# Pacing of the key and value prefetch at the start of the attention phase, and the place of the first attention-output split among the output-weight transposes

A Trainium2 kernel in raw Bass, reviewed for correctness before it was run.

## The reference

~~~python
import numpy as np
import jax
import jax.numpy as jnp
def _softmax(x, axis=-1):
    return jax.nn.softmax(x, axis=axis)
def _gelu(x):
    return jax.nn.gelu(x, approximate=True)
def _silu(x):
    return jax.nn.silu(x)
def _sigmoid(x):
    return jax.nn.sigmoid(x)
def _layernorm(x, axis=-1, eps=1e-05):
    m = jnp.mean(x, axis=axis, keepdims=True)
    v = jnp.var(x, axis=axis, keepdims=True)
    return (x - m) / jnp.sqrt(v + eps)
def _scatter_add(tgt, idx, src, axis=0):
    return tgt.at[idx].add(src)
def _segment_sum(src, seg, n):
    return jax.ops.segment_sum(src, seg, n)
kernel_name = 'mk_cond_resid_d2_seqx_r8_8d8e6d'
def setup_inputs(seed: int=0):
    np.random.seed(seed)
    _w = jnp.asarray
    def _rec_inputs():
        import jax
        import jax.numpy as jnp
        _rk = jax.random.key(seed)
        x = -7.109e-05 + 0.9999 * jax.random.normal(jax.random.fold_in(_rk, 1), (32, 32, 512), jnp.float32)
        _lenS = 32 - jax.random.randint(jax.random.fold_in(_rk, 7), (32,), 0, max(1, 32 // 4) + 1, jnp.int32)
        _lenS2 = 32 - jax.random.randint(jax.random.fold_in(_rk, 8), (32,), 0, max(1, 32 // 4) + 1, jnp.int32)
        itok_B_0_30 = jax.random.randint(jax.random.fold_in(_rk, 11), (32,), 0, 31, jnp.int32)
        itok_Bx16_0_63 = jax.random.randint(jax.random.fold_in(_rk, 12), (32, 16), 0, 64, jnp.int32)
        itok_B_207_1644 = jax.random.randint(jax.random.fold_in(_rk, 13), (32,), 207, 1645, jnp.int32)
        return (x, itok_B_0_30, itok_Bx16_0_63, itok_B_207_1644)
    x, itok_B_0_30, itok_Bx16_0_63, itok_B_207_1644 = _rec_inputs()
    def _L0_cond_setup():
        import jax, jax.numpy as jnp
        import numpy as np
        B, C, D, T, S = (64, 32, 32, 512, 32)
        key = jax.random.key(seed)
        k1, k2, k3 = jax.random.split(key, 3)
        x = jax.random.normal(k1, (B, C, T), dtype=jnp.float32)
        subjects = jax.random.randint(k2, (B,), 0, S, dtype=jnp.int64)
        weights = jax.random.normal(k3, (S, C, D), dtype=jnp.float32) * (1.0 / np.sqrt(C))
        return {'x': x, 'subjects': subjects, 'weights': weights}
    _L0_cond_all = _L0_cond_setup()
    _L0_cond_in = {k: v for k, v in _L0_cond_all.items() if k in ('weights',)}
    del _L0_cond_all
    def _L1_cond_setup():
        import jax, jax.numpy as jnp
        import numpy as np
        B, S, HID = (4, 128, 512)
        D, HQ, HK = (128, 32, 8)
        PAGES, PSIZE, NPP = (64, 32, 16)
        THETA = 10000.0
        EPS = 1e-06
        SCALE = 1.0 / float(np.sqrt(D))
        def _rmsnorm(t, w):
            var = jnp.mean(t * t, axis=-1, keepdims=True)
            return t * jax.lax.rsqrt(var + EPS) * w
        def _rope(t, pos):
            inv_freq = 1.0 / THETA ** (jnp.arange(0, D, 2, dtype=jnp.float32) / D)
            freqs = pos[..., None].astype(jnp.float32) * inv_freq
            cos = jnp.cos(freqs)[:, :, None, :]
            sin = jnp.sin(freqs)[:, :, None, :]
            t1, t2 = (t[..., :D // 2], t[..., D // 2:])
            return jnp.concatenate([t1 * cos - t2 * sin, t2 * cos + t1 * sin], axis=-1)
        key = jax.random.key(seed)
        ks = jax.random.split(key, 10)
        x = jax.random.normal(ks[0], (B, S, HID), jnp.float32)
        Wq = jax.random.normal(ks[1], (HQ * D, HID), jnp.float32) * 0.02
        Wk = jax.random.normal(ks[2], (HK * D, HID), jnp.float32) * 0.02
        Wv = jax.random.normal(ks[3], (HK * D, HID), jnp.float32) * 0.02
        Wo = jax.random.normal(ks[4], (HID, HQ * D), jnp.float32) * 0.02
        q_norm_w = jax.random.uniform(ks[5], (D,), jnp.float32)
        k_norm_w = jax.random.uniform(ks[6], (D,), jnp.float32)
        k_cache = jax.random.normal(ks[7], (PAGES, PSIZE, HK, D), jnp.float32)
        v_cache = jax.random.normal(ks[8], (PAGES, PSIZE, HK, D), jnp.float32)
        block_table = jnp.arange(B * NPP, dtype=jnp.int32).reshape(B, NPP)
        cache_seqlens = jax.random.randint(ks[9], (B,), 0, 475).astype(jnp.int32)
        return dict(x=x, Wq=Wq, Wk=Wk, Wv=Wv, Wo=Wo, q_norm_w=q_norm_w, k_norm_w=k_norm_w, k_cache=k_cache, v_cache=v_cache, block_table=block_table, cache_seqlens=cache_seqlens)
    _L1_cond_all = _L1_cond_setup()
    _L1_cond_in = {k: v for k, v in _L1_cond_all.items() if k in ('Wq', 'Wk', 'Wv', 'Wo', 'q_norm_w', 'k_norm_w', 'k_cache', 'v_cache')}
    del _L1_cond_all
    return {'x': x, 'itok_B_0_30': itok_B_0_30, 'itok_Bx16_0_63': itok_Bx16_0_63, 'itok_B_207_1644': itok_B_207_1644, 'L0_cond_weights': _L0_cond_in['weights'], 'L1_cond_Wq': _L1_cond_in['Wq'], 'L1_cond_Wk': _L1_cond_in['Wk'], 'L1_cond_Wv': _L1_cond_in['Wv'], 'L1_cond_Wo': _L1_cond_in['Wo'], 'L1_cond_q_norm_w': _L1_cond_in['q_norm_w'], 'L1_cond_k_norm_w': _L1_cond_in['k_norm_w'], 'L1_cond_k_cache': _L1_cond_in['k_cache'], 'L1_cond_v_cache': _L1_cond_in['v_cache']}
def reference(x, itok_B_0_30, itok_Bx16_0_63, itok_B_207_1644, L0_cond_weights, L1_cond_Wq, L1_cond_Wk, L1_cond_Wv, L1_cond_Wo, L1_cond_q_norm_w, L1_cond_k_norm_w, L1_cond_k_cache, L1_cond_v_cache):
    import jax
    import jax.numpy as jnp
    def _L0_cond_ref(x, subjects, weights):
        import jax, jax.numpy as jnp
        import numpy as np
        B, C, D, T, S = (64, 32, 32, 512, 32)
        w = weights[subjects]
        return jnp.einsum('bct,bcd->bdt', x, w)
    def _L1_cond_ref(x, Wq, Wk, Wv, Wo, q_norm_w, k_norm_w, k_cache, v_cache, block_table, cache_seqlens):
        import jax, jax.numpy as jnp
        import numpy as np
        B, S, HID = (4, 128, 512)
        D, HQ, HK = (128, 32, 8)
        PAGES, PSIZE, NPP = (64, 32, 16)
        THETA = 10000.0
        EPS = 1e-06
        SCALE = 1.0 / float(np.sqrt(D))
        def _rmsnorm(t, w):
            var = jnp.mean(t * t, axis=-1, keepdims=True)
            return t * jax.lax.rsqrt(var + EPS) * w
        def _rope(t, pos):
            inv_freq = 1.0 / THETA ** (jnp.arange(0, D, 2, dtype=jnp.float32) / D)
            freqs = pos[..., None].astype(jnp.float32) * inv_freq
            cos = jnp.cos(freqs)[:, :, None, :]
            sin = jnp.sin(freqs)[:, :, None, :]
            t1, t2 = (t[..., :D // 2], t[..., D // 2:])
            return jnp.concatenate([t1 * cos - t2 * sin, t2 * cos + t1 * sin], axis=-1)
        bsz, seqlen, _ = x.shape
        q = jnp.einsum('bsd,ed->bse', x, Wq).reshape(bsz, seqlen, HQ, D)
        k = jnp.einsum('bsd,ed->bse', x, Wk).reshape(bsz, seqlen, HK, D)
        v = jnp.einsum('bsd,ed->bse', x, Wv).reshape(bsz, seqlen, HK, D)
        q = _rmsnorm(q, q_norm_w)
        k = _rmsnorm(k, k_norm_w)
        pos = cache_seqlens[:, None] + jnp.arange(seqlen)[None, :]
        q = _rope(q, pos)
        k = _rope(k, pos)
        L = NPP * PSIZE
        kc = k_cache[block_table].reshape(bsz, L, HK, D)
        vc = v_cache[block_table].reshape(bsz, L, HK, D)
        k_all = jnp.concatenate([kc, k], axis=1)
        v_all = jnp.concatenate([vc, v], axis=1)
        valid_c = jnp.arange(L)[None, :] < cache_seqlens[:, None]
        valid = jnp.concatenate([valid_c, jnp.ones((bsz, seqlen), dtype=bool)], axis=1)
        rep = HQ // HK
        k_all = jnp.repeat(k_all, rep, axis=2)
        v_all = jnp.repeat(v_all, rep, axis=2)
        scores = jnp.einsum('bqhd,bkhd->bhqk', q, k_all) * SCALE
        scores = jnp.where(valid[:, None, None, :], scores, -1e+30)
        probs = jax.nn.softmax(scores, axis=-1)
        o = jnp.einsum('bhqk,bkhd->bqhd', probs, v_all)
        o = o.reshape(bsz, seqlen, HQ * D)
        return jnp.einsum('bse,de->bsd', o, Wo)
    x = x + _L0_cond_ref(x, itok_B_0_30, L0_cond_weights)
    x = x + _L1_cond_ref(x, L1_cond_Wq, L1_cond_Wk, L1_cond_Wv, L1_cond_Wo, L1_cond_q_norm_w, L1_cond_k_norm_w, L1_cond_k_cache, L1_cond_v_cache, itok_Bx16_0_63, itok_B_207_1644)
    return x
_drawn_inputs = setup_inputs
def setup_inputs(seed=0):
    import zlib
    import numpy as np
    out = dict(_drawn_inputs(seed))
    spreads = {}
    factors = {'L1_cond_Wk': 51.442,
     'L1_cond_Wv': 63.273,
     'L1_cond_q_norm_w': 3.514,
     'L1_cond_k_norm_w': 49.187,
     'L1_cond_k_cache': 8.0,
     'L1_cond_v_cache': 8.0}
    for name, (base, spread) in spreads.items():
        noise = np.random.default_rng([zlib.crc32(name.encode()), seed]).standard_normal(out[name].shape)
        drawn = base * np.exp(spread * noise) if base else spread * noise
        out[name] = jnp.asarray(drawn.astype(out[name].dtype))
    for name, factor in factors.items():
        out[name] = (out[name] * factor).astype(out[name].dtype)
    return out
~~~

## The kernel before

This version passed the check below.

Parts that the change does not touch are left out, as marked.

~~~python
from contextlib import ExitStack
import numpy as np
import concourse.bass as bass
from concourse import mybir
F32 = mybir.dt.float32
F32R = mybir.dt.float32r
F16 = mybir.dt.float16
I32 = mybir.dt.int32
ALU = mybir.AluOpType
ACT = mybir.ActivationFunctionType
SP_ENGINE = mybir.EngineType.SP
AX_X = mybir.AxisListType.X
P = 128
B, SEQ, HID = 32, 32, 512
D, HQ, HK = 128, 32, 8
REP = HQ // HK
PAGES, PSIZE, NPP = 64, 32, 16
L = NPP * PSIZE
KEYS = L + SEQ
SUBJECTS = 32
EPS = 1e-6
SCALE = 1.0 / float(np.sqrt(D))
MASKED = 1e30
HALF_D = D // 2
GB = P // SEQ
NG = B // GB
KC = HID // P
CH = 512
HPC = CH // D
SCALE_BITS = 14
P_SCALE = 2.0**SCALE_BITS
FLOOR_QK, FLOOR_V = 1e-12, 1e-25
BIGGEST = 1e38
SPLIT = 2 * PSIZE
BLK = HPC * SPLIT
NHALF = HK // HPC
NCH = L // P
TWO_PI = 2.0 * np.pi
# ... lines 39 to 41 left out
ROUND_MAGIC = 1.5 * 2.0**23
PI_BELOW = 3.1415925
def words(tile):
    return tile[:].bitcast(F32)
def build(nc, x, seq_idx, table, seqlens, l0_w, wq, wk, wv, wo, qw, kw, k_cache, v_cache,
          ident_d, key_pos_d, inv_freq_d, tok_pos_d, block_mask_d, out):
    persist = ExitStack()
    NKCH = PAGES // GB
    ROWS2 = 2 * P
    NWV = HK * D // ROWS2
    NSCAN = 2 * NKCH + NWV
    NSUM = NSCAN + NG
    NTOP = 4
    QS, KS, VS = 0, 1, 2
    def allocate(stack):
        def sb(name, shape, dt=F32):
            return stack.enter_context(nc.sbuf_tensor(name, shape, dt))
        def psum(name, shape):
            return stack.enter_context(nc.psum_tensor(name, shape, F32))
        return sb, psum
    def sem(name):
        return persist.enter_context(nc.semaphore(name))
    k_pages_t = nc.dram_tensor("k_pages_t", (PAGES, D, NHALF * BLK), F16).ap()
    k_new_t = nc.dram_tensor("k_new_t", (B, D, NHALF * BLK), F16).ap()
    q_t = nc.dram_tensor("q_t", (B, D, HK * BLK), F16).ap()
    v_pages = nc.dram_tensor("v_pages", (PAGES * PSIZE, HK * 2 * D), F16).ap()
    v_new = nc.dram_tensor("v_new", (B, SEQ, HK, 2 * D), F16).ap()
    o_t = nc.dram_tensor("o_t", (B, NHALF, D, HPC * P), F32).ap()
    sb, _ = allocate(persist)
    ident = sb("ident", [P, P])
    x0 = sb("x0", [P, NG, HID])
    page_ids = sb("page_ids", [1, B * NPP], I32)
    v_row = sb("v_row", [P, B * NCH], I32)
    bound = sb("bound", [P, 3])
    power = sb("power", [P, 3])
# ... lines 77 to 96 left out
    cos_t = sb("cos_t", [P, NG, HALF_D])
    page_f = sb("page_f", [P, B * NPP])
    table_all = sb("table_all", [P, B * NPP], I32)
    w_gath = sb("w_gath", [P, NG, SEQ])
    w_diag = sb("w_diag", [P, NG, GB, SEQ])
    tok_pos = sb("tok_pos", [P, 1])
    block_mask = sb("block_mask", [P, GB])
    page_of = sb("page_of", [P, B * NCH])
    subj_all = sb("subj_all", [P, B], I32)
    w_rows = sb("w_rows", [P, NG], I32)
# ... lines 107 to 117 left out
    NCN = 3
# ... lines 119 to 129 left out
    NPJ = 3
# ... lines 131 to 139 left out
    NST = 6
# ... lines 141 to 149 left out
    for i in range(2):
        kt.append(sb(f"kt{i}", [P, NPP + 1, NHALF * BLK], F16))
        qt.append(sb(f"qt{i}", [P, HK, BLK], F16))
    vs = [sb(f"vs{i}", [P, NCH, HK, 2, D], F16) for i in range(2)]
    NPR = 2 * HPC
    probs = sb("probs", [P, NPR // 2, 2 * KEYS])
# ... lines 156 to 158 left out
    NPT = 3
    pt_hi = [sb(f"pt_hi{i}", [P, NCH, P], F16) for i in range(NPT)]
    pt_lo = [sb(f"pt_lo{i}", [P, NCH, P], F16) for i in range(NPT)]
    ptn = [sb(f"ptn{i}", [4 * SEQ, 2, P], F16) for i in range(2)]
    o_norm = [sb(f"o_norm{i}", [P, HPC, D]) for i in range(2)]
    o_stage = [sb(f"o_stage{i}", [P, HPC * P]) for i in range(2)]
    ps_s = [psum(f"ps_s{i}", [P, 1024]) for i in range(2)]
    NTB, NOB = 3, 1
# ... lines 167 to 178 left out
    WOH, NWO = 4, 3
    LAST = HQ // WOH - 1
    reused = ExitStack()
    sb2, _ = allocate(reused)
    wo_nat = {(LAST - 2 + k) % NWO: sb2(f"wo_nat{k}", [P, KC, WOH * D]) for k in range(NWO)}
    reused.close()
    os_hi.append(sb("os_hi1", [P, HQ // NHALF, GB, SEQ], F32R))
    os_lo.append(sb("os_lo1", [P, HQ // NHALF, GB, SEQ], F32R))
    NWB = 6
    ps_w = [psum(f"ps_w{i}", [P, CH]) for i in range(NWB)]
    ps_y = [psum(f"ps_y{i}", [P, HID]) for i in range(2)]
    phase3.close()
    d_const, d_tok, d_x, d_gath = sem("d_const"), sem("d_tok"), sem("d_x"), sem("d_gath")
    d_w = [sem(f"d_w{i}") for i in range(2)]
    d_c = [sem(f"d_c{i}") for i in range(NCN)]
    d_cst = [sem(f"d_cst{i}") for i in range(2)]
    a_scan, a_xsum, a_nsum, v_tops, v_scale = (sem(n) for n in ("a_scan", "a_xsum", "a_nsum", "v_tops", "v_scale"))
    t_top, v_diag2, t_bcast = sem("t_top"), sem("v_diag2"), sem("t_bcast")
    a_vchi, v_vclo, v_vrow = sem("a_vchi"), sem("v_vclo"), sem("v_vrow")
    d_st = [sem(f"d_st{i}") for i in range(NST)]
    v_rows, v_chain = sem("v_rows"), sem("v_chain")
    v_ang, a_sin, v_rope, v_diag = sem("v_ang"), sem("a_sin"), sem("v_rope"), sem("v_diag")
    t_l0, v_x0 = sem("t_l0"), sem("v_x0")
    t_tr, a_trhi, v_trlo = sem("t_tr"), sem("a_trhi"), sem("v_trlo")
    t_proj, a_proj, v_proj = sem("t_proj"), sem("a_proj"), sem("v_proj")
    v_eps, a_root = sem("v_eps"), sem("a_root")
    p_rot, v_roped = sem("p_rot"), sem("v_roped")
    t_rt, a_rthi, v_rtlo = sem("t_rt"), sem("a_rthi"), sem("v_rtlo")
    d_const2 = sem("d_const2")
    d_kt = [sem(f"d_kt{i}") for i in range(2)]
    d_qt = [sem(f"d_qt{i}") for i in range(2)]
    d_vs = [sem(f"d_vs{i}") for i in range(2)]
    d_vn = [sem(f"d_vn{i}") for i in range(2)]
    d_ost = [sem(f"d_ost{i}") for i in range(2)]
    t_qk, v_max, a_exp = sem("t_qk"), sem("v_max"), sem("a_exp")
    v_mask, p_zero = sem("v_mask"), sem("p_zero")
    t_t, a_thi, v_tlo = sem("t_t"), sem("a_thi"), sem("v_tlo")
    t_tn, a_tnhi, v_tnlo = sem("t_tn"), sem("a_tnhi"), sem("v_tnlo")
    t_pv, t_pvn = sem("t_pv"), sem("t_pvn")
    v_rec, v_on, t_to, a_ost = sem("v_rec"), sem("v_on"), sem("t_to"), sem("a_ost")
    d_wo = [sem(f"d_wo{i}") for i in range(NWO)]
    d_of = [sem(f"d_of{i}") for i in range(2)]
    d_out = [sem(f"d_out{i}") for i in range(2)]
    t_w, a_whi, v_wlo = sem("t_w"), sem("a_whi"), sem("v_wlo")
    a_oshi, v_oslo, t_y, v_res = sem("a_oshi"), sem("v_oslo"), sem("t_y"), sem("v_res")
    chunks = [("q", wq, c) for c in range(HK)] + [("k", wk, 0), ("k", wk, 1), ("v", wv, 0), ("v", wv, 1)]
    units = [(c, g) for c in range(len(chunks)) for g in range(NG)]
    NU = len(units)
    NN = NG * (HK + NHALF)
    passes = ([("scan", n) for n in range(NSCAN)] + [("k", n) for n in range(NKCH)]
              + [("v", n) for n in range(NKCH)])
    pass_no = {t: n for n, t in enumerate(passes)}
    tasks = [("tr", "w", 0, kc) for kc in range(KC)]
    for g in range(NG + 1):
        if g < NG:
            tasks.append(("l0", g))
        if g >= 1:
            tasks.append(("tr", "x", g - 1, 0))
    PER_UNIT = {u: [] for u in range(NU)}
    for n in range(NSCAN):
        PER_UNIT[2 + n].append(("scan", n))
    TOPS0 = 3 + NSCAN
    for n, t in enumerate((("tops",), ("top_row",), ("scales",))):
        PER_UNIT[TOPS0 + 2 * n].append(t)
    for h in range(2):
        PER_UNIT[TOPS0 + 6 + 2 * h].append(("k_table", h))
    K0 = TOPS0 + 7
    V0, V1 = 70, NU - 3
    for n in range(NKCH * NHALF):
        PER_UNIT[K0 + n * (V0 - K0) // (NKCH * NHALF)].append(("tr", "k", n // NHALF, n % NHALF))
    for n in range(NKCH):
        PER_UNIT[V0 + n * (V1 - V0) // NKCH].append(("vc", n))
    PREFETCH = NU - 10
    for u in range(NU):
        early = [("norm", u - 1)] if 1 <= u <= NN else []
        late = [("normed", t[1]) for t in early]
        if 2 <= u <= NN + 1:
            late.append(("add", u - 2))
        if 3 <= u <= NN + 2:
            late.append(("post", u - 3))
        tasks += early
        if u >= NN:
            tasks += late
        tasks.append(("proj", u))
        c, g = units[u]
        if c + 1 < len(chunks) and g % 2 == 0:
            tasks.append(("tr", "w", c + 1, g // 2))
        tasks += [t for t in PER_UNIT[u] if t[0] == "tr"]
        if u < NN:
            tasks.append(("root", u))
            tasks += late
        tasks += [t for t in PER_UNIT[u] if t[0] != "tr"]
    jobs = [t for t in tasks if t[0] == "tr"]
    job_no = {t[1:]: n for n, t in enumerate(jobs)}
    NHB = B * NHALF
    NP2 = B * HK
    STEPS = NP2 + 2
    def at(i, place):
        n, rest = divmod(i - place, HPC)
        return n if rest == 0 and 0 <= n < NHB else None
    TO, TN, WN, ON = HPC + 1, 2, 3, HPC
    tjobs = []
    for i in range(STEPS):
        if i < NP2:
            tjobs.append(("t", i))
        if at(i, TO) is not None:
            tjobs.append(("to", at(i, TO)))
        if at(i, TN) is not None:
            tjobs.append(("tn", at(i, TN)))
    tjob_no = {t: n for n, t in enumerate(tjobs)}
    def at_pair(i):
        return (0, L - SEQ)[i % 2]
    def at_old(i):
        return (0, L)[i % 2]
    def at_new(i):
        return (L, L - SEQ)[i % 2]
    def probs_of(i):
        return probs[:, (i % NPR) // 2, (i % 2) * KEYS:(i % 2 + 1) * KEYS]
    def evacuated(eng, n):
        if n < 0:
            return
        kind, i = tjobs[n]
        if kind == "t":
            eng.wait_ge(v_tlo, i + 1)
        elif kind == "tn":
            eng.wait_ge(v_tnlo, i + 1)
        else:
            eng.wait_ge(a_ost, i + 1)
    def all_stored(eng):
        for i in range(NST):
            eng.wait_ge(d_st[i], 16 * (NU // NST))
        for i in range(2):
            eng.wait_ge(d_cst[i], 16 * NKCH)
    def add_residual(dve, g):
        dve.wait_ge(t_y, NHALF * (g + 1))
        if g >= 2:
            dve.wait_ge(d_out[g % 2], 16 * (g // 2))
        dve.tensor_tensor(result[g % 2][:], ps_y[g % 2][:], x0[:, g, :], ALU.add).then_inc(v_res, 1)
    def k_staged(ch):
        return c_stage[ch % 2][:].rearrange("p (a h s f) -> p a h s f", a=GB, h=NHALF, s=2)
    def v_staged(ch):
        return c_stage[ch % 2][:].rearrange("p (j s d) -> p j s d", j=HK, s=2)
    OS_AT = (WOH, WOH * LAST - 1)
    HEADS = HQ // NHALF
    def by_head(tile):
        return tile[:].rearrange("p b (h t) -> p h b t", t=SEQ)
    with persist, nc.Block() as block:
        @block.sync
        def _(sp):
            def load_x(h):
                tiles = slice(h * NG // 2, (h + 1) * NG // 2)
                sp.dma_start(x0[:, tiles, :], x.rearrange("(g a) c t -> (a c) g t", a=GB)[:, tiles, :]).then_inc(d_x, 16)
            for dst, src in ((subj_all, seq_idx), (seq_all, seqlens)):
                sp.dma_start(dst[:], src.rearrange("(a b) -> a b", a=1).to_broadcast((P, B))).then_inc(d_tok, 16)
            sp.dma_start(tok_pos[:], tok_pos_d).then_inc(d_tok, 16)
            sp.dma_start(inv_freq[:], inv_freq_d.to_broadcast((P, HALF_D))).then_inc(d_tok, 16)
            load_x(0)
            sp.dma_start(block_mask[:], block_mask_d).then_inc(d_const, 16)
            sp.dma_start(ident[:], ident_d).then_inc(d_const, 16)
            sp.dma_start(norm_q[:], qw.rearrange("(a d) -> a d", a=1).to_broadcast((P, D))).then_inc(d_const, 16)
            sp.dma_start(norm_k[:], kw.rearrange("(a d) -> a d", a=1).to_broadcast((P, D))).then_inc(d_const, 16)
            sp.dma_start(table_all[:], table.rearrange("(a b) n -> a (b n)", a=1).to_broadcast((P, B * NPP))
                         ).then_inc(d_const, 16)
            def load_w(c):
                _, w, k = chunks[c]
                if c >= 2:
                    sp.wait_ge(t_tr, job_no[("w", c - 2, KC - 1)] + 1)
                sp.dma_start(w_nat[c % 2][:], w[k * CH:(k + 1) * CH, :].rearrange("(j p) h -> p j h", p=P)
                             ).then_inc(d_w[c % 2], 16)
            def load_c(n):
                what, ch = passes[n]
                if what == "scan" and ch >= 2 * NKCH:
                    r0 = ROWS2 * (ch - 2 * NKCH)
                    src = wv[r0:r0 + ROWS2, :].rearrange("(p a) h -> p (a h)", a=2)
                else:
                    cache = v_cache if what == "v" or what == "scan" and ch >= NKCH else k_cache
                    ch %= NKCH
                    src = cache[GB * ch:GB * (ch + 1)].rearrange("a t h d -> (a t) (h d)")
                sp.dma_start(c_nat[n % NCN][:], src).then_inc(d_c[n % NCN], 16)
            def load_keys(b):
                s = b % 2
                if b >= 2:
                    sp.wait_ge(t_qk, HK * (b - 1))
                sp.dma_start(qt[s][:].rearrange("p j f -> p (j f)"), q_t[b]).then_inc(d_qt[s], 16)
                sp.dma_start(kt[s][:, NPP, :], k_new_t[b]).then_inc(d_kt[s], 16)
                _, pages = nc.values_load_multi_w_load_instructions(
                    page_ids[0:1, b * NPP:(b + 1) * NPP], engines=[SP_ENGINE], min_val=0, max_val=PAGES - 1,
                    skip_runtime_bounds_check_because="page_ids is clamped to the pages on the vector engine")
                for pg, page in enumerate(pages):
                    sp.dma_start(kt[s][:, pg, :], k_pages_t[bass.ds(page, 1)].rearrange("a d f -> (a d) f")
                                 ).then_inc(d_kt[s], 16)
            def load_new_v(b):
                s = b % 2
                if b >= 2:
                    sp.wait_ge(t_pvn, NHALF * (b - 1))
                for j in range(4):
                    sp.dma_start(vn[s][SEQ * j:SEQ * (j + 1), :, j % 2],
                                 v_new[b].rearrange("t (m j) f -> j t m f", j=2)[j % 2]).then_inc(d_vn[s], 16)
            load_w(0)
            load_x(1)
            sp.wait_ge(d_gath, 16 * NG)
            load_w(1)
            sp.dma_start(key_pos[:], key_pos_d.to_broadcast((P, L))).then_inc(d_const2, 16)
            for n in range(NCN):
                load_c(n)
            for t in tasks:
                if t == ("proj", PREFETCH):
                    for i in range(NST):
                        sp.wait_ge(d_st[i], 16 * len(range(i, NN, NST)))
                    for i in range(2):
                        sp.wait_ge(d_cst[i], 16 * NKCH // 2)
                    sp.wait_ge(v_rope, 4)
                    sp.wait_ge(v_vrow, 1)
                    load_keys(0)
                if t[:2] == ("tr", "k") and t[3] == NHALF - 1:
                    ch = t[2]
                    sp.wait_ge(v_trlo, job_no[t[1:]] + 1)
                    sp.dma_start(k_pages_t[GB * ch:GB * (ch + 1)].rearrange("a d f -> d a f"),
                                 c_stage[ch % 2][:].rearrange("p (a f) -> p a f", a=GB)
                                 ).then_inc(d_cst[ch % 2], 16)
                    load_c(pass_no["k", ch] + NCN)
                if t[0] == "vc":
                    ch = t[1]
                    sp.wait_ge(v_vclo, ch + 1)
                    sp.dma_start(v_pages[P * ch:P * (ch + 1)], c_stage[ch % 2][:]).then_inc(d_cst[ch % 2], 16)
                    if ch + NCN < NKCH:
                        load_c(pass_no["v", ch] + NCN)
                if t[0] == "scan":
                    sp.wait_ge(a_scan, t[1] + 1)
                    load_c(t[1] + NCN)
                if t[0] == "proj":
                    c, g = units[t[1]]
                    if g == 0 and c + 2 < len(chunks):
                        load_w(c + 2)
                if t[0] == "proj" and t[1] >= NN:
                    u = t[1]
                    c, g = units[u]
                    sp.wait_ge(v_proj, u + 1)
                    k = HPC * chunks[c][2]
                    sp.dma_start(v_new[GB * g:GB * (g + 1), :, k:k + HPC].rearrange("b t j f -> (b t) (j f)"),
                                 stage[u % NST][:]).then_inc(d_st[u % NST], 16)
                if t[0] == "post":
                    u = t[1]
                    c, g = units[u]
                    kind, _, k = chunks[c]
                    sp.wait_ge(v_rtlo, u + 1)
                    dst = (q_t if kind == "q" else k_new_t)[GB * g:GB * (g + 1), :, k * BLK:(k + 1) * BLK]
                    sp.dma_start(dst.rearrange("b d f -> d b f"), stage[u % NST][:].rearrange("p (b f) -> p b f", b=GB)
                                 ).then_inc(d_st[u % NST], 16)
            def load_wo(k):
                if k >= NWO:
                    sp.wait_ge(t_w, WOH * (k - NWO + 1))
                sp.dma_start(wo_nat[k % NWO][:],
                             wo[:, k * WOH * D:(k + 1) * WOH * D].rearrange("(j p) f -> p j f", p=P)
                             ).then_inc(d_wo[k % NWO], 16)
            def store_o(n):
                sp.wait_ge(a_ost, n + 1)
                sp.dma_start(o_t[n // NHALF, n % NHALF], o_stage[n % 2][:]).then_inc(d_ost[n % 2], 16)
            all_stored(sp)
            sp.wait_ge(p_zero, 4)
            load_new_v(0)
            sp.wait_ge(d_vs[0], 16 * NCH)
            for b in range(B):
                if b + 1 < B:
                    load_keys(b + 1)
                    load_new_v(b + 1)
                if 0 <= b - (B - 2 - NWO) < NWO:
                    load_wo(b - (B - 2 - NWO))
                if b >= 1:
                    store_o(2 * b - 2)
                    store_o(2 * b - 1)
            store_o(NHB - 2)
            store_o(NHB - 1)
            for i in range(2):
                sp.wait_ge(d_ost[i], 16 * NHB // 2)
            def load_of(m):
                g, h = divmod(m, NHALF)
                if m >= 2:
                    sp.wait_ge(v_oslo, m - 1)
                sp.dma_start(of[m % 2][:], o_t[GB * g:GB * (g + 1), h].rearrange("b d f -> d b f")
                             ).then_inc(d_of[m % 2], 16)
            load_of(0)
            load_of(1)
            for k in range(NWO, HQ // WOH):
                load_wo(k)
            for m in range(NG * NHALF):
                if m >= 2:
                    load_of(m)
                if m % NHALF == 1 and m // NHALF >= 1:
                    g = m // NHALF - 1
                    sp.wait_ge(v_res, g + 1)
                    sp.dma_start(out[GB * g:GB * (g + 1)].rearrange("b s t -> (b s) t"), result[g % 2][:]
                                 ).then_inc(d_out[g % 2], 16)
            g = NG - 1
            sp.wait_ge(v_res, g + 1)
            sp.dma_start(out[GB * g:GB * (g + 1)].rearrange("b s t -> (b s) t"), result[g % 2][:]
                         ).then_inc(d_out[g % 2], 16)
            for i in range(2):
                sp.wait_ge(d_out[i], 16 * NG // 2)
        @block.gpsimd
        def _(pool):
            pool.wait_ge(v_rows, GB)
            for g in range(NG):
                pool.indirect_dma_start(w_gath[:, g, :], None, l0_w.rearrange("s c d -> (s c) d"),
                                        bass.IndirectOffsetOnAxis(ap=w_rows[:, g:g + 1], axis=0)
                                        ).then_inc(d_gath, 16)
            for i in range(2):
                pool.memset(mask[i][:], 0.0).then_inc(p_zero, 1)
                pool.memset(vn[i][:], 0.0).then_inc(p_zero, 1)
            for t in tasks:
                if t[0] != "normed":
                    continue
                u = t[1]
                c, g = units[u]
                kind = chunks[c][0]
                pool.wait_ge(v_rope, 2 if kind == "q" else 4)
                pool.wait_ge(v_proj, u + 1)
                if u >= 2:
                    pool.wait_ge(v_roped, u - 1)
                s = u % 2
                a_tab = rope_a[kind][:, g:g + 1, :].to_broadcast((P, HPC, D))
                pool.tensor_tensor(rot_a[s][:], normed[s][:], a_tab, ALU.mult)
                for h in range(2):
                    b_tab = rope_b[kind][:, g:g + 1, h * HALF_D:(h + 1) * HALF_D].to_broadcast((P, HPC, HALF_D))
                    last = pool.tensor_tensor(rot_b[s][:, :, h * HALF_D:(h + 1) * HALF_D],
                                              normed[s][:, :, (1 - h) * HALF_D:(2 - h) * HALF_D], b_tab, ALU.mult)
                last.then_inc(p_rot, 1)
            def load_v(b):
                if b >= 2:
                    pool.wait_ge(t_pv, HK * (b - 1))
                for c in range(NCH):
                    pool.indirect_dma_start(vs[b % 2][:, c].rearrange("p j s d -> p (j s d)"), None, v_pages,
                                            bass.IndirectOffsetOnAxis(
                                                ap=v_row[:, b * NCH + c:b * NCH + c + 1], axis=0)
                                            ).then_inc(d_vs[b % 2], 16)
            for i in range(2):
                pool.wait_ge(d_cst[i], 16 * NKCH)
            pool.wait_ge(t_proj, NU)
            load_v(0)
            pool.wait_ge(d_kt[1], 16 * (NPP + 1))
            for b in range(B):
                if b + 1 < B:
                    load_v(b + 1)
        @block.scalar
        def _(act):
            act.wait_ge(v_ang, 1)
            act.activation(sin_t[:], red_a[:], ACT.Sin)
            act.activation(cos_t[:], red_b[:], ACT.Sin).then_inc(a_sin, 1)
            act.wait_ge(d_const, 16 * 5)
            for i, w in enumerate((norm_q, norm_k)):
                act.activation(squares[i][:, 0, :], w[:], ACT.Abs, accum_out=norm_sums[:, i:i + 1]).then_inc(a_nsum, 1)
            for t in tasks:
                if t[0] == "tr":
                    n = job_no[t[1:]]
                    act.wait_ge(t_tr, n + 1)
                    src = ps_tr[n % 2][:]
                    if t[1] == "x":
                        act.activation(squares[t[2] % 2][:].rearrange("p h d -> p (h d)"), x0[:, t[2], :], ACT.Abs,
                                       accum_out=abs_sums[:, NSCAN + t[2]:NSCAN + t[2] + 1]).then_inc(a_xsum, 1)
                        act.activation(x0t_hi[:, :, t[2] * P:(t[2] + 1) * P],
                                       src.rearrange("p (k t) -> p k t", k=KC), ACT.Copy).then_inc(a_trhi, 1)
                    elif t[1] == "w":
                        if t[2] >= 2:
                            act.wait_ge(t_proj, NG * (t[2] - 1))
                        act.activation(wt_hi[t[2] % 2][:, t[3], :], src, ACT.Copy).then_inc(a_trhi, 1)
                    else:
                        act.wait_ge(v_scale, 2)
                        if t[2] >= 2:
                            act.wait_ge(d_cst[t[2] % 2], 16 * (t[2] // 2))
                        act.activation(k_staged(t[2])[:, :, t[3], 0], src.rearrange("p (a f) -> p a f", a=GB),
                                       ACT.Copy, scale=scale[:, KS:KS + 1]).then_inc(a_trhi, 1)
                elif t[0] == "scan":
                    n = t[1]
                    act.wait_ge(d_c[n % NCN], 16 * (n // NCN + 1))
                    act.activation(c_nat[n % NCN][:], c_nat[n % NCN][:], ACT.Abs,
                                   accum_out=abs_sums[:, n:n + 1]).then_inc(a_scan, 1)
                elif t[0] == "vc":
                    ch = t[1]
                    n = pass_no["v", ch]
                    act.wait_ge(d_c[n % NCN], 16 * (n // NCN + 1))
                    act.wait_ge(d_cst[ch % 2], 16 * ((NKCH + ch) // 2))
                    act.activation(v_staged(ch)[:, :, 0, :], c_nat[n % NCN][:].rearrange("p (j d) -> p j d", j=HK),
                                   ACT.Copy, scale=scale[:, VS:VS + 1]).then_inc(a_vchi, 1)
                elif t[0] == "proj":
                    u = t[1]
                    act.wait_ge(t_proj, u + 1)
                    if u >= NN:
                        act.wait_ge(d_st[u % NST], 16 * (u // NST))
                        act.activation(stage[u % NST][:].rearrange("p (j s d) -> p j s d", j=HPC, s=2)[:, :, 0, :],
                                       ps_proj[u % NPJ][:].rearrange("p (j d) -> p j d", j=HPC),
                                       ACT.Copy, scale=scale[:, VS:VS + 1]).then_inc(a_proj, 1)
                    else:
                        if u == 0:
                            act.wait_ge(a_xsum, NG)
                        for j in range(HPC):
                            last = act.activation(squares[u % 2][:, j, :], ps_proj[u % NPJ][:, j * D:(j + 1) * D],
                                                  ACT.Square, accum_out=sum_sq[u % NPJ][:, j:j + 1])
                        last.then_inc(a_proj, 1)
                elif t[0] == "root":
                    u = t[1]
                    if u == 0:
                        act.wait_ge(v_eps, 1)
                    act.wait_ge(a_proj, u + 1)
                    act.activation(root[u % NPJ][:], sum_sq[u % NPJ][:], ACT.Sqrt, bias=d_eps[:, 0:1]).then_inc(a_root, 1)
                elif t[0] == "post":
                    u = t[1]
                    act.wait_ge(t_rt, u + 1)
                    act.wait_ge(d_st[u % NST], 16 * (u // NST))
                    st = stage[u % NST][:].rearrange("p (b s j t) -> p b s j t", b=GB, s=2, j=HPC)
                    src = ps_rt[u % 2][:].rearrange("p (j b t) -> p b j t", j=HPC, b=GB)
                    act.activation(st[:, :, 0], src, ACT.Copy).then_inc(a_rthi, 1)
            def exp(i):
                act.wait_ge(v_max, i + 1)
                if i % HPC == 0 and i >= NPR:
                    act.wait_ge(v_rec, i // HPC - 1)
                pr = probs_of(i)
                act.activation(pr, pr, ACT.Exp, bias=neg_max[:, i % NPR:i % NPR + 1], scale=-1.0,
                               accum_out=row_sum[:, i % NPR:i % NPR + 1]).then_inc(a_exp, 1)
            def t_hi(i):
                act.wait_ge(t_t, i + 1)
                if i >= NPT:
                    act.wait_ge(t_pv, i - NPT + 1)
                act.activation(pt_hi[i % NPT][:].rearrange("p c r -> p (c r)"), ps_t[tjob_no["t", i] % NTB][:],
                               ACT.Copy, scale=P_SCALE).then_inc(a_thi, 1)
            def tn_hi(n):
                act.wait_ge(t_tn, n + 1)
                if n >= 2:
                    act.wait_ge(t_pvn, n - 1)
                act.activation(ptn[n % 2][0:2 * SEQ].rearrange("p m r -> p (m r)"),
                               ps_t[tjob_no["tn", n] % NTB][0:2 * SEQ, 0:2 * P], ACT.Copy, scale=P_SCALE
                               ).then_inc(a_tnhi, 1)
            def o_out(n):
                act.wait_ge(t_to, n + 1)
                if n >= 2:
                    act.wait_ge(d_ost[n % 2], 16 * (n // 2))
                act.activation(o_stage[n % 2][:], ps_t[tjob_no["to", n] % NTB][:], ACT.Copy).then_inc(a_ost, 1)
            exp(0)
            exp(1)
            for i in range(STEPS):
                if i < NP2:
                    t_hi(i)
                if i + 2 < NP2:
                    exp(i + 2)
                if at(i, TO) is not None:
                    o_out(at(i, TO))
                if at(i, TN) is not None:
                    tn_hi(at(i, TN))
            for i in range(2):
                act.wait_ge(d_ost[i], 16 * NHB // 2)
            def split_hi(m):
                act.wait_ge(d_of[m % 2], 16 * (m // 2 + 1))
                if m >= 2:
                    act.wait_ge(t_y, m - 1)
                act.activation(os_hi[m % 2][:], by_head(of[m % 2]), ACT.Copy).then_inc(a_oshi, 1)
            for h in range(HQ):
                act.wait_ge(t_w, h + 1)
                act.activation(wot_hi[:, h, :], ps_w[h % NWB][:], ACT.Copy).then_inc(a_whi, 1)
                if h == OS_AT[0]:
                    split_hi(0)
                if h == OS_AT[1]:
                    split_hi(1)
            for m in range(2, NG * NHALF):
                split_hi(m)
        @block.vector
        def _(dve):
            chain = [0]
            def link(ins):
                chain[0] += 1
                ins.then_inc(v_chain, 1)
                dve.wait_ge(v_chain, chain[0])
            dve.memset(d_eps[:], D * EPS).then_inc(v_eps, 1)
            dve.wait_ge(d_tok, 16 * 4)
            for a in range(GB):
                mine = slice(SEQ * a, SEQ * (a + 1))
                dve.tensor_scalar(w_rows[mine, :], subj_all[mine, a::GB], float(SEQ), tok_pos[mine, 0:1],
                                  ALU.mult, ALU.add).then_inc(v_rows, 1)
            for a in range(GB):
                mine = slice(SEQ * a, SEQ * (a + 1))
                dve.tensor_scalar(pos[mine, :], seq_all[mine, a::GB], tok_pos[mine, 0:1], None, ALU.add
                                  ).then_inc(v_chain, 1)
# ... lines 659 to 890 left out
            for h in range(HQ):
                dve.wait_ge(a_whi, h + 1)
                dve.tensor_tensor(wot_lo[:, h, :], ps_w[h % NWB][:], wot_hi[:, h, :], ALU.subtract).then_inc(v_wlo, 1)
                if h == OS_AT[0]:
                    split_lo(0)
                if h == OS_AT[1]:
                    split_lo(1)
            for m in range(NG * NHALF):
# ... lines 899 to 904 left out
        def _(pe):
# ... lines 906 to 969 left out
            def scores(i):
                b, jj = divmod(i, HK)
                s = b % 2
                if jj == 0:
                    pe.wait_ge(d_kt[s], 16 * (NPP + 1) * (b // 2 + 1))
                    pe.wait_ge(d_qt[s], 16 * (b // 2 + 1))
                if i >= 2:
# ... lines 977 to 981 left out
                for n2, (a, b) in enumerate(((0, 0), (0, 1), (1, 0))):
                    pe.matmul(old, q[:, a], k[:, b, 0:NPP], start=n2 == 0, stop=n2 == 2)
                    ins = pe.matmul(new, q[:, a], k[:, b, NPP], start=n2 == 0, stop=n2 == 2)
                ins.then_inc(t_qk, 1)
            def transpose_p(i):
                pe.wait_ge(a_exp, i + 1)
                evacuated(pe, tjob_no["t", i] - NTB)
                for c in range(NCH):
                    ins = pe.transpose(ps_t[tjob_no["t", i] % NTB][:, c * P:(c + 1) * P],
                                       probs_of(i)[:, SEQ * (i % 2) + c * P:SEQ * (i % 2) + (c + 1) * P], ident[:])
# ... lines 992 to 999 left out
            def weigh(i):
                b, j = divmod(i, HK)
                n = i // HPC
                if j == 0:
                    pe.wait_ge(d_vs[b % 2], 16 * NCH * (b // 2 + 1))
                if i % HPC == 0 and n >= NOB:
                    pe.wait_ge(v_on, n - NOB + 1)
                pe.wait_ge(v_tlo, i + 1)
                for c in range(NCH):
                    v = vs[b % 2][:, c, j]
                    for k, (p, part) in enumerate(((pt_hi, 0), (pt_hi, 1), (pt_lo, 0))):
# ... lines 1011 to 1052 left out
            for h in range(HQ):
                k, hh = divmod(h, WOH)
                pe.wait_ge(d_wo[k % NWO], 16 * (k // NWO + 1))
                if h >= NWB:
# ... lines 1057 to 1076 left out
_INS = ["x", "itok_B_0_30", "itok_Bx16_0_63", "itok_B_207_1644", "L0_cond_weights", "L1_cond_Wq", "L1_cond_Wk",
# ... lines 1078 to 1089 left out
def kernel(**inputs):
# ... lines 1091 to 1095 left out
    for name, a in given:
        arrays[f"in_{name}"] = a
        args.append(nc.dram_tensor(f"in_{name}", a.shape, mybir.dt.from_np(a.dtype), kind="ExternalInput").ap())
    out = nc.dram_tensor("out_0", (B, SEQ, HID), F32, kind="ExternalOutput").ap()
# ... lines 1100 to 1103 left out
~~~

## The change

The change tightens two phase boundaries. At the start of attention, the sync engine queues batch 1's keys without waiting for batch 0's values. The gpsimd engine starts gathering batch 1's values once about half of batch 1's key pages are in. In the output projection, the first high/low split of the attention output moves from head 4 to head 11, so the scalar and vector engines can drain the output-weight transposes before they turn to it.

~~~diff
--- before.py
+++ after.py
@@ -317,9 +317,9 @@
     def k_staged(ch):
         return c_stage[ch % 2][:].rearrange("p (a h s f) -> p a h s f", a=GB, h=NHALF, s=2)
     def v_staged(ch):
         return c_stage[ch % 2][:].rearrange("p (j s d) -> p j s d", j=HK, s=2)
-    OS_AT = (WOH, WOH * LAST - 1)
+    OS_AT = (3 * WOH - 1, WOH * LAST - 1)
     HEADS = HQ // NHALF
     def by_head(tile):
         return tile[:].rearrange("p b (h t) -> p h b t", t=SEQ)
     with persist, nc.Block() as block:
@@ -436,9 +436,8 @@
                 sp.dma_start(o_t[n // NHALF, n % NHALF], o_stage[n % 2][:]).then_inc(d_ost[n % 2], 16)
             all_stored(sp)
             sp.wait_ge(p_zero, 4)
             load_new_v(0)
-            sp.wait_ge(d_vs[0], 16 * NCH)
             for b in range(B):
                 if b + 1 < B:
                     load_keys(b + 1)
                     load_new_v(b + 1)
@@ -514,9 +513,9 @@
             for i in range(2):
                 pool.wait_ge(d_cst[i], 16 * NKCH)
             pool.wait_ge(t_proj, NU)
             load_v(0)
-            pool.wait_ge(d_kt[1], 16 * (NPP + 1))
+            pool.wait_ge(d_kt[1], 16 * (NPP // 2))
             for b in range(B):
                 if b + 1 < B:
                     load_v(b + 1)
         @block.scalar
~~~

## The check

The check is the build for the chip, then a run in the instruction-level simulator with its race detector on. The run must end, and the outputs must be finite and agree with the reference within bounds. The ways it can end:

A. it passes
B. a data race: two accesses to the same memory (SBUF, PSUM or DRAM) that nothing orders, a PSUM bank conflict among them
C. a semaphore race: a wait that different increments can meet, or an increment or clear that is not ordered with a wait and can change what the wait sees
D. deadlock or hang: instructions wait on each other for ever, whether the build finds the cycle, the simulator stops, or the run times out
E. NaN or inf turns up in an output or on the way
F. wrong values: finite, but they differ from the reference by more than the check allows
G. a read of memory that was never written or still holds another tile's data, or an access out of bounds
H. the build refuses the kernel: no space, an operand or instruction that the hardware rules do not allow, or a check of the builder such as low-precision accumulation
I. the chip stops the program with an error

## The review, before the run

**Split position.** `LAST` is 7, so `OS_AT` goes from (4, 27) to (11, 27). ACT and DVE both use the symbol, so `split_hi(0)` and `split_lo(0)` move together.

`split_hi(0)` waits for `d_of[0]`. SP issues `load_of(0)` and `load_of(1)` before `load_wo(3)`, the first load that waits on `t_w`. ACT at head 11 therefore waits on nothing that depends on its own later work, and no cycle appears.

`load_of(2)` waits for `v_oslo` >= 1, but only after all `load_wo` calls have been issued. The last of those needs `t_w` >= 20, which does not depend on `load_of(2)`.

The aliased pair `os_hi1`/`os_lo1` overlays `wo_nat` slots 2 and 0, last used for k = 5 and k = 6. It is first written at head 27, after `t_w` >= 28. That index is unchanged, so this is safe.

**Removed `sp.wait_ge(d_vs[0], 16 * NCH)`.** The question is whether SP's writes to `kt[1]`, `qt[1]` and `vn[1]` lost an ordering against phase-1 buffers in the same bytes.
- The removed wait implied `t_proj` >= NU and all `d_cst`, through the gpsimd queue.
- SP still has both. It waits for `v_proj` up to 96 before the value stores, and `all_stored(sp)` covers every `d_st` (16 per slot, 6 slots, 96 units) and every `d_cst`.
- Rotation scratch is covered by `v_rtlo`, and the cache reads by `v_vclo`.
- `vn[1]` is zeroed before `p_zero` reaches 4, which SP still awaits.
- PE keeps its own `pe.wait_ge(d_vs[b % 2], 16 * NCH * (b // 2 + 1))`, so no reader of `vs[0]` relied on SP.

No data hazard is visible here. Deadlock looks closed too: SP now issues `load_keys(1)` unconditionally, so the gpsimd wait on `d_kt[1]` is always eventually met.

**Changed `pool.wait_ge(d_kt[1], 16 * (NPP // 2))`.** This place deserves the least trust. The threshold drops from 272 to 128.

`load_keys(1)` puts 17 DMAs on `d_kt[1]`: one for `k_new_t[b]` and 16 for pages, each adding 16. SP has no wait between them, so all 17 can be in flight together. At 272 exactly one set of increments meets the wait, namely all of them. At 128 any eight of the 17 can meet it, as can partial counts from more than eight.

The Trainium skill's DMA page says completion is not FIFO per issuing engine, and that DMAs sharing a semaphore can fill each other's count. Coming from one queue therefore does not fix which increments count.

The wait guards no bytes of `kt[1]`; it only paces `load_v(1)`. The values would be right on any timing, because every increment of `d_kt[1]` follows `all_stored(sp)` in SP order. A detector that judges the semaphore itself would still see an ambiguous wait.

The visible code avoids this pattern elsewhere:
- ACT waits for all five `d_const` loads although it needs only the norm weights.
- DVE waits for all four `d_tok` loads.
- The later `key_pos` load has its own `d_const2`.
- Slot semaphores such as `d_c`, `d_st` and `d_cst` carry one DMA at a time.

The readers of `d_x`, which two loads share, are left out. A partial wait there would weaken this inference.

**Overwrites by `load_v(1)`.** `vs[1]` might overlay phase-1 storage such as `stage`. Any true completion on `d_kt[1]` still orders it after the stores. If the detector took no ordering from an ambiguous wait, the report could instead be a data race.

**Numerics, shapes, space.** No operand, dtype, tile or matmul group changes, so wrong values, NaN and a build refusal are unlikely.

Chances: A 0.33, B 0.05, C 0.56, D 0.02, E 0.005, F 0.01, G 0.015, H 0.005, I 0.005.

Forecast: C

## The result

The version failed with a semaphore race.

~~~text
SemaphoreRace: Pool (I-5051) waits for semaphore $151 d_kt1 >= 128, which can be met by SP (I-586) (incremented it to 16), SP (I-624) (incremented it to 32), SP (I-629) (incremented it to 48), SP (I-634) (incremented it to 64), SP (I-639) (incremented it to 80), SP (I-644) (incremented it to 96), SP (I-649) (incremented it to 112), SP (I-654) (incremented it to 128) and also by SP (I-654) (incremented it to 128), SP (I-659) (incremented it to 144), SP (I-664) (incremented it to 160), SP (I-669) (incremented it to 176), SP (I-674) (incremented it to 192), SP (I-679) (incremented it to 208), SP (I-684) (incremented it to 224), SP (I-689) (incremented it to 240): on hardware the wait may pass after either.
~~~

## The repair

A later version passed the same check. Against the failing version:

~~~diff
--- before.py
+++ after.py
@@ -508,19 +508,19 @@
                 for c in range(NCH):
                     pool.indirect_dma_start(vs[b % 2][:, c].rearrange("p j s d -> p (j s d)"), None, v_pages,
                                             bass.IndirectOffsetOnAxis(
                                                 ap=v_row[:, b * NCH + c:b * NCH + c + 1], axis=0)
                                             ).then_inc(d_vs[b % 2], 16)
             for i in range(2):
                 pool.wait_ge(d_cst[i], 16 * NKCH)
             pool.wait_ge(t_proj, NU)
             load_v(0)
-            pool.wait_ge(d_kt[1], 16 * (NPP // 2))
+            pool.wait_ge(t_pv, 3)
             for b in range(B):
                 if b + 1 < B:
                     load_v(b + 1)
         @block.scalar
         def _(act):
             act.wait_ge(v_ang, 1)
             act.activation(sin_t[:], red_a[:], ACT.Sin)
             act.activation(cos_t[:], red_b[:], ACT.Sin).then_inc(a_sin, 1)
             act.wait_ge(d_const, 16 * 5)
~~~

## Why

The failing line is `pool.wait_ge(d_kt[1], 16 * (NPP // 2))`. `NPP` is 16, so the threshold is 128, as the message prints it.

`d_kt[1]` is first incremented by `load_keys(1)`, which SP issues in trip 0 of its batch loop; `load_keys(0)` uses `d_kt[0]`. That call puts 17 DMAs on `d_kt[1]`: one from `k_new_t[b]`, then one for each of 16 pages. Each adds 16, for a total of 272. No SP wait stands between them, so they can be in flight together.

In the message, I-586 takes the semaphore to 16. Having the lowest instruction number, it is presumably the `k_new_t` load. I-624, taking it to 32, is then the first page, and later entries are five instruction numbers apart.

The message gives two ways to meet the wait. One is I-586 through I-654, eight DMAs ending at 128. The other is I-654 through I-689, also eight DMAs, whose increments in this run ended at 240. Eight times 16 is 128 in both lists. Nothing orders the completions, so either set can release Pool. The two sets share only I-654, so passing the wait does not say which loads have landed.

The old line, `pool.wait_ge(d_kt[1], 16 * (NPP + 1))`, asked for 272, which needs all 17. The next DMAs on `d_kt[1]` come from `load_keys(3)`, behind `sp.wait_ge(t_qk, HK * (b - 1))`, that is `t_qk` >= 16. PE reaches the batch 1 scores in that count only after its own wait for `16 * (NPP + 1)` on `d_kt[1]`. No increment from batch 3 could therefore stand in for one from batch 1.

The repair replaces that one line with `pool.wait_ge(t_pv, 3)`. The increments of `t_pv` are in lines left out. Its uses (`HK * (b - 1)` in `load_v`, `i - NPT + 1` in `t_hi`) fit one increment per pair, made by PE as it finishes weighing. One engine working in order makes the count 3 mean a particular amount of progress.

This removes the ambiguous wait; it does not merely hide the report. It also changes the pacing: `load_v(1)` now follows progress in weighing batch 0 instead of key-page arrival. No cycle is visible, because the values that `weigh(0)` to `weigh(2)` need come from `load_v(0)`, queued on Pool ahead of the new wait.

The move of `OS_AT[0]` to `3 * WOH - 1` and the removal of `sp.wait_ge(d_vs[0], 16 * NCH)` both remain in the version that passed. They have nothing to do with the failure.

Putting 272 back while keeping the other two edits should also remove the ambiguity (not run). The message names only 15 of the 17 DMAs, up to 240, and nothing shown says why it chose that second set of eight. The evidence also does not show which pacing is faster.

## On a chip

The ambiguity is real on a chip: the Trainium skill's page on DMA bandwidth and descriptors says DMAs on one queue need not complete in order, and that DMAs sharing a semaphore can fill each other's counts. In the code shown it would only vary when `load_v(1)` starts, since PE waits for all 272 before reading `kt[1]` and every increment follows `all_stored(sp)` in SP order. No harm to the data is shown; this rests on the code and that page, with the allocation lines left out and no chip run.

## The review in hindsight

The review forecast C and named the right line and mechanism. The step that decided it was counting the DMAs behind the threshold: "At 272 exactly one set of increments meets the wait, namely all of them. At 128 any eight of the 17 can meet it". The message shows two such sets of eight.

It also separated two questions that are easy to merge. It found that the wait "guards no bytes of `kt[1]`; it only paces `load_v(1)`", and still forecast a failure because the semaphore can be judged without any data hazard. Stopping at the data argument would have led to A.

Its clearance of the `OS_AT` move and of the removed SP wait holds up: both are in the repaired version that passed. Its support from the rest of the kernel, that shared semaphores such as `d_const` and `d_tok` are awaited at their full total, was a sound reading of the code shown. It openly noted that the readers of `d_x` were left out. No real flaw decided anything.

## What to carry to other kernels

When a change lowers the threshold of a wait on a DMA semaphore, count the DMAs that can be in flight on it. If nothing orders their completions, and the threshold lies above what is already known to have landed but below the count that all of them together bring the semaphore to, different sets of completions can meet the wait, and issuing them from one queue does not fix which. This check refuses such a wait even where it only paces work and guards no data. To pace on progress, look for a count that one engine raises in order, as the repair does, or wait on the full total of the DMAs and check that any later DMA on the same semaphore is issued only once its engine is ordered after them or after that wait.
